# A change to a kernel

A Trainium2 kernel in Tile. Each change is traced through the code before it is run; then its result is given, and at the end why.

## The inputs

From the reference program:

~~~python
kernel_name = 'mk_cond_seq_d1_seqx_r2_beb6f3'
def setup_inputs(seed: int=0):
    np.random.seed(seed)
    _w = jnp.asarray
    def _rec_inputs():
        import jax
        import jax.numpy as jnp
        _rk = jax.random.key(seed)
        x = 1.648e-05 + 1 * jax.random.normal(jax.random.fold_in(_rk, 1), (2, 2048, 576), jnp.float32)
        _lenS = 2048 - jax.random.randint(jax.random.fold_in(_rk, 7), (2,), 0, max(1, 2048 // 4) + 1, jnp.int32)
        _lenS2 = 2048 - jax.random.randint(jax.random.fold_in(_rk, 8), (2,), 0, max(1, 2048 // 4) + 1, jnp.int32)
        cond_1152 = 0.00914911 + 1.00357 * jax.random.normal(jax.random.fold_in(_rk, 11), (2, 576), jnp.float32)
        return (x, cond_1152)
    x, cond_1152 = _rec_inputs()
    def _L0_cond_setup():
        import jax, jax.numpy as jnp
        import numpy as np
        HID = 576
        HEADS = 16
        HD = HID // HEADS
        MLP = int(HID * 4.0)
        def _ln(x, eps, gamma=None, beta=None):
            mu = jnp.mean(x, axis=-1, keepdims=True)
            var = jnp.mean(jnp.square(x - mu), axis=-1, keepdims=True)
            y = (x - mu) / jnp.sqrt(var + eps)
            if gamma is not None:
                y = y * gamma + beta
            return y
        key = jax.random.key(seed)
        ks = jax.random.split(key, 12)
        B, N, C = (8, 512, HID)
        s = lambda k, *sh: jax.random.normal(k, sh, dtype=jnp.float32) * 0.02
        return {'x': jax.random.normal(ks[0], (B, N, C), dtype=jnp.float32), 'c': jax.random.normal(ks[1], (B, C), dtype=jnp.float32), 'w_qkv': s(ks[2], C, 3 * C), 'b_qkv': jnp.zeros((3 * C,), jnp.float32), 'w_proj': s(ks[3], C, C), 'b_proj': jnp.zeros((C,), jnp.float32), 'qn_g': jnp.ones((HD,), jnp.float32), 'qn_b': jnp.zeros((HD,), jnp.float32), 'kn_g': jnp.ones((HD,), jnp.float32), 'kn_b': jnp.zeros((HD,), jnp.float32), 'w1': s(ks[4], C, MLP), 'b1': jnp.zeros((MLP,), jnp.float32), 'w2': s(ks[5], MLP, C), 'b2': jnp.zeros((C,), jnp.float32), 'w_ada': s(ks[6], C, 6 * C), 'b_ada': jnp.zeros((6 * C,), jnp.float32)}
    _L0_cond_all = _L0_cond_setup()
    _L0_cond_in = {k: v for k, v in _L0_cond_all.items() if k in ('w_qkv', 'b_qkv', 'w_proj', 'b_proj', 'qn_g', 'qn_b', 'kn_g', 'kn_b', 'w1', 'b1', 'w2', 'b2', 'w_ada', 'b_ada')}
    del _L0_cond_all
    return {'x': x, 'cond_1152': cond_1152, 'L0_cond_w_qkv': _L0_cond_in['w_qkv'], 'L0_cond_b_qkv': _L0_cond_in['b_qkv'], 'L0_cond_w_proj': _L0_cond_in['w_proj'], 'L0_cond_b_proj': _L0_cond_in['b_proj'], 'L0_cond_qn_g': _L0_cond_in['qn_g'], 'L0_cond_qn_b': _L0_cond_in['qn_b'], 'L0_cond_kn_g': _L0_cond_in['kn_g'], 'L0_cond_kn_b': _L0_cond_in['kn_b'], 'L0_cond_w1': _L0_cond_in['w1'], 'L0_cond_b1': _L0_cond_in['b1'], 'L0_cond_w2': _L0_cond_in['w2'], 'L0_cond_b2': _L0_cond_in['b2'], 'L0_cond_w_ada': _L0_cond_in['w_ada'], 'L0_cond_b_ada': _L0_cond_in['b_ada']}
~~~

## The kernel

This version passes the check below. Parts that the changes do not touch are left out, as marked.

~~~python
from contextlib import ExitStack, contextmanager
import concourse.bass as bass
import concourse.tile as tile
from concourse import mybir
from concourse.masks import make_identity
from concourse._compat import with_exitstack
F32 = mybir.dt.float32
F32R = mybir.dt.float32r
I32 = mybir.dt.int32
AF = mybir.ActivationFunctionType
ALU = mybir.AluOpType
AX = mybir.AxisListType
PSUM = bass.MemoryType.PSUM
P = 128
BOUND = 32.0
FULL = 4
NKC = FULL + 1
# ... lines 18 to 40 left out
):
    nc = tc.nc
    B, N, C = x.shape
    MLP = w1.shape[1]
    HD = qn_g.shape[0]
    H = C // HD
    NT = N // P
    NPAIR = H // 2
    HALF = C // 2
    BLK = 512
    NBLK = N // BLK
    TPB = BLK // P
    NF = MLP // P
    HV = HD + 1
    NQK = 2 * C // P
    SCALE = HD**-0.5
    const = ctx.enter_context(tc.tile_pool(name="const", bufs=1))
    dram = ctx.enter_context(tc.tile_pool(name="dram", bufs=1, space=bass.MemoryType.DRAM))
    psum = {}
    @contextmanager
    def psum_pools():
        with (
            tc.tile_pool(name="ps_s", bufs=3, space=PSUM) as psum["s"],
            tc.tile_pool(name="ps_a", bufs=1, space=PSUM) as psum["a"],
# ... lines 65 to 72 left out
    def opened(name, bufs=1, side="left"):
        stack = ExitStack()
        pool = stack.enter_context(tc.tile_pool(name=name, bufs=bufs, side=side, reuse_waits="tile"))
        return pool, stack.close
    def opened_psum(**bufs):
        stack = ExitStack()
        for n, count in bufs.items():
            psum[n] = stack.enter_context(
                tc.tile_pool(name=f"ps_{n}", bufs=count, space=PSUM, reuse_waits="tile")
# ... lines 82 to 91 left out
    def halves(ap):
        return ap.rearrange("p (a f) -> p a f", a=2)
# ... lines 94 to 102 left out
    with tc.tile_pool(name="bound", bufs=1, side="right") as bound:
# ... lines 104 to 114 left out
        product = bound.tile([1, 1], F32, name="product")
# ... lines 116 to 138 left out
        ps = bank()[:, :PART]
# ... lines 140 to 165 left out
        ps = ada_rows(was)
        rows = pool.tile([P, 384], F32, name="rows", bufs=1)
# ... lines 168 to 180 left out
        bb = pool.tile([P, 384], F32, name="rows", bufs=1)[:, :PART]
# ... lines 182 to 191 left out
        ps = ada_rows(was)
# ... lines 193 to 198 left out
    LATER = ((4, 3), (3, 2))
    gb_rows = const.tile([P, 2, 2], F32, name="gb_rows")
    gb_at = const.tile([P, 2, 2, 2], F32, name="gb_at")
    x_first = const.tile([P, C + 64], F32, name="x_first")
# ... lines 203 to 219 left out
    with psum_pools(), tc.tile_pool(name="ada", bufs=2) as ada:
        raw = ada.tile([P, NKC, B], F32, name="raw")
# ... lines 222 to 234 left out
        turned = s_tile()
# ... lines 236 to 271 left out
    def transposed(src, tail, apart=False):
        ps = s_tile()
        t4, t1 = ps[:, 0, :], (s_tile() if apart else ps)[:, 1, :]
        for k in range(FULL):
            nc.tensor.transpose(t4[:, k * P : (k + 1) * P], src[:, k * P : (k + 1) * P], ident)
        nc.tensor.transpose(t1[:, :P], tail, ident)
        return t4, t1
    def modulated(dst, src, which, b, apart=False):
        t4, t1 = transposed(*src, apart)
# ... lines 281 to 288 left out
    def part_tiles(pool, cols, **bufs):
        return (
            pool.tile([P, FULL, cols], F32, name="xnt", **bufs),
            pool.tile([P, 2, cols], F32R, name="xnt4", **bufs),
            pool.tile([P, P], F32, name="tail", bufs=1),
        )
    def affine(which, k, b):
        return dict(bias=mod[:, which, k, b : b + 1], scale=mod[:, which + 1, k, b : b + 1])
    def last_modulated(dst, cols, t1, which, b):
        _, parts, tail = dst
# ... lines 299 to 305 left out
    def weight_parts(dst, src):
        nc.vector.tensor_copy(dst[0:64], src)
        nc.vector.tensor_tensor(dst[64:128], src, dst[0:64].bitcast(F32), ALU.subtract)
# ... lines 309 to 325 left out
        parts = (whole, halved) if turn % 2 == 0 else (halved, whole)
        for part in parts:
            part(outs, stationary, moving, part is parts[0])
    def attention_inputs(b, qk, vt, vv):
        with tc.tile_pool(name=f"a1_{b}", bufs=1) as a1, tc.tile_pool(name=f"a2_{b}", bufs=3) as a2:
            wq = a1.tile([P, NKC, 3 * C], F32, name="wq")
            bq = a1.tile([P, 3 * C], F32, name="bq")
# ... lines 333 to 340 left out
                xnt = a2.tile([P, NKC, P], F32, name="xnt")
# ... lines 342 to 365 left out
                sums = a2.tile([P, 2, H], F32, name="sums")
# ... lines 367 to 371 left out
                sq = a2.tile([P, 2, H, HD], F32, name="sq", bufs=2)
                nc.scalar.activation(sq.rearrange("p w h d -> p w (h d)"), qk[:, :, t, :], AF.Square)
                var = a2.tile([P, 2, H], F32, name="var")
                nc.vector.tensor_reduce(var, sq, AX.X, ALU.add)
                nc.scalar.activation(var, var, AF.Sqrt, bias=eps5, scale=1.0 / HD)
                inv = a2.tile([P, 2, H], F32, name="inv")
# ... lines 378 to 387 left out
    def attention(b, qk, vt):
        with tc.tile_pool(name=f"b1_{b}", bufs=1) as b1p, tc.tile_pool(name=f"b2_{b}", bufs=2) as b2p:
# ... lines 390 to 397 left out
            def by_feature(n, p, blk, dst, g):
                st = stage[n, blk % 2]
                src = qk[:, 1 if n == "k" else 0, blk * TPB : (blk + 1) * TPB, p * 2 * HD : (p + 1) * 2 * HD]
                nc.gpsimd.tensor_copy(
                    st[:, :, :, 0:HD], src.rearrange("p t (h d) -> p t h d", d=HD)
                )
                tp = s_tile()[:, 0, :]
                for i in range(TPB):
                    nc.tensor.transpose(
                        tp[:, i * P : (i + 1) * P], st[:, i].rearrange("p h e -> p (h e)"), ident
                    )
                nc.vector.tensor_scalar(dst, tp, gains[g], biases[g], ALU.mult, ALU.add)
# ... lines 410 to 464 left out
                ot = b2p.tile([P, BLK], F32, name="ot")
# ... lines 466 to 470 left out
                inv = b2p.tile([P, TPB, 2], F32, name="inv")
# ... lines 472 to 486 left out
            for p in range(NPAIR):
                behind = None
                for s in range(steps):
                    qb, kc = divmod(s, NT)
# ... lines 491 to 501 left out
                    behind = (acc, pt, kc)
# ... lines 503 to 506 left out
    def projection(b, qk):
        with tc.tile_pool(name=f"c1_{b}", bufs=1) as c1, tc.tile_pool(name=f"c2_{b}", bufs=3) as c2:
            wp = c1.tile([P, NKC, C], F32, name="wp")
            load_rows(wp, w_proj)
            g1, gb1 = gate_rows(c1, 0, b), gate_rows(c1, 1, b)
            def by_feature(t):
                ott = c2.tile([P, NKC, P], F32, name="ott")
                tail = c2.tile([P, 2, 64], F32, name="tail")
                nc.gpsimd.tensor_copy(
                    tail, qk[:, 0, t, 512:576].unsqueeze(1).to_broadcast([P, 2, 64])
                )
                t4, t1 = transposed(qk[:, 0, t, 0:512], tail.rearrange("p a e -> p (a e)"))
                nc.scalar.copy(ott[:, 0:4, :].rearrange("p k n -> p (k n)"), t4)
                nc.scalar.copy(ott[:, 4, :], t1[:, :P])
                return ott
            ott = by_feature(0)
            for t in range(NT):
# ... lines 524 to 526 left out
                ahead = by_feature(t + 1) if t + 1 < NT else None
# ... lines 528 to 539 left out
    def block_of_any():
        gains_by_partition()
        with tc.tile_pool(name="ada_later", bufs=2) as ada:
            gates(ada_weights(ada, GATES[0]), gate_biases(ada, GATES[0], GATES[2]), *GATES[:2])
            later = feature_biases(ada, LATER[0], nc.sync)
            features(feature_rows(ada, ada_weights(ada, LATER[0]), later), LATER[1])
        with tc.tile_pool(name="qkv", bufs=1) as qkvp:
# ... lines 547 to 553 left out
        with tc.tile_pool(name="m1", bufs=1) as m1, tc.tile_pool(name="m2", bufs=2) as m2:
# ... lines 555 to 575 left out
                xnt = m2.tile([P, NKC, BLK], F32, name="xnt")
# ... lines 577 to 614 left out
    def head_rows(first, count=HD):
        at = first
        while at < first + count:
            n = min(P - at % P, first + count - at)
            yield at // P, at % P, at - first, n
# ... lines 620 to 635 stand in the diff
        qm = [kv.tile([P, BLK], F32, name="qm0"), None]
        ke = [kv.tile([P, N // 2], F32, name=f"ke{i}") for i in range(2)]
        qe = [kv.tile([P, BLK], F32, name=f"qe{i}") for i in range(2)]
# ... lines 639 to 645 stand in the diff
        low_k, low_q, sign_k, sign_q = (kv.tile([P, 1], F32, name=f"part{i}") for i in range(4))
        parts = ident.rearrange("p (r a b) -> p r a b", a=2, b=2)
        nc.vector.tensor_reduce(low_k, parts[:, :, 1, :], AX.XY, ALU.add)
        nc.vector.tensor_reduce(low_q, parts[:, :, :, 1], AX.XY, ALU.add)
        for low, sign in ((low_k, sign_k), (low_q, sign_q)):
            nc.vector.tensor_scalar(sign, low, -2.0, 1.0, ALU.mult, ALU.add)
# ... lines 652 to 655 left out
        def rows_taken(queue, main, ends, halves, first, src, dst):
            rest = HD - DIMS
            for c in halves:
                for h in range(2):
                    r0, f0 = 32 * (2 * c + h), first + h * HD
                    queue.dma_start(out=main[r0 : r0 + DIMS, dst], in_=qk_rows["dram"][f0 : f0 + DIMS, src(c)])
                    values = qk_rows["dram"][f0 + DIMS : f0 + HD, src(c)]
                    queue.dma_start(
# ... lines 664 to 671 stand in the diff
                at[0][0:DIMS, :].rearrange("p (i d) -> p i d", d=DIMS),
                ident[0:DIMS, 0:DIMS].unsqueeze(1).to_broadcast([DIMS, 4, DIMS]),
            )
            for i in range(4):
                nc.vector.tensor_copy(
                    at[1][DIMS : 2 * DIMS, 32 * i : 32 * i + 16].rearrange("p (d r) -> p d r", r=4),
                    ident[DIMS : 2 * DIMS, DIMS:HD].unsqueeze(2).to_broadcast([DIMS, 4, 4]),
                )
            ps = s_tile()[:, 0, 0:8]
            for i, sel in at.items():
                nc.tensor.matmul(
                    ps[:, 4 * i : 4 * i + 4], sel, gb_rows.rearrange("p i w -> p (i w)"), start=True, stop=True
                )
            nc.vector.tensor_copy(gb_at.rearrange("p e i w -> p (e i w)"), ps)
        def scaled(dst, part, rows, w, of_ends=0):
            gain, bias = (gb_at[rows, of_ends, i, w : w + 1] for i in range(2))
            nc.vector.tensor_scalar(dst, part, gain, bias, ALU.mult, ALU.add)
        def parted(ends, rows, w):
            low, sign = ((low_q, sign_q), (low_k, sign_k))[w]
            n = min(ends.shape[1], BLK)
            for c0 in range(0, ends.shape[1], n):
                part, up, value = ends[rows, c0 : c0 + n], high[rows, :n], ended[rows, :n]
# ... lines 694 to 698 left out
        def take_k(p):
# ... lines 700 to 705 left out
            full = slice(0, P)
# ... lines 707 to 711 left out
        def take_k_block(t0, t1):
            c, k0 = divmod(t0 * P, N // 2)
            dst, rows = slice(k0, k0 + (t1 - t0) * P), slice(64 * c, 64 * c + 64)
            rows_taken(nc.sync, km[0], ke[0], (c,), C, lambda c: slice(t0 * P, t1 * P), dst)
            def made():
                scaled(km[0][rows, dst], km[0][rows, dst], rows, 1)
                parted(ke[0][:, dst], rows, 1)
            return made
        def take_q(p, qb):
            i, full = qb % 2, slice(0, P)
            src = lambda c: slice(qb * BLK, (qb + 1) * BLK)
            rows_taken(nc.sync, qm[i], qe[i], range(2), p * 2 * HD, src, slice(0, BLK))
            return [lambda: scaled(qm[i], qm[i], full, 0), lambda: parted(qe[i], full, 0)]
        def last_chunk(dst, w, groups, f):
# ... lines 726 to 750 stand in the diff
            queue.dma_start(out=xt[:, :C], in_=src)
            return xt
        def tile_normed(xt):
            return rows_normed(xs["pool"], xt)
        SQ = 32
        def tile_turned(xt, queue):
            rows_normed(xs["pool"], xt, repeated=False)
# ... lines 758 to 764 stand in the diff
            by_square = turned.rearrange("(k d) (g j) -> g d k j", d=SQ, j=SQ)
            for g in range(P // SQ):
                queue.dma_start(
                    out=by_square[g], in_=squares[g * SQ : (g + 1) * SQ, :].rearrange("p (k j) -> p k j", j=SQ)
                )
            return turned
        def turned_loaded(dst, cols, turned, queue):
            full, parts, _ = dst
            queue.dma_start(out=full[:, :, cols], in_=turned[0:512, :].rearrange("(k p) n -> p k n", p=P))
            for r0 in (0, 64):
                queue.dma_start(out=parts[r0 : r0 + 64, 1, cols].bitcast(F32), in_=turned[512:576, :])
        def turned_modulated(dst, cols, which, b):
            full, parts, _ = dst
            for k in range(FULL):
# ... lines 779 to 864 stand in the diff
                    for k in range(FULL) if 0 in steps else ():
                        nc.tensor.matmul(out_a, full[:, k, :], wq[:, k, f], start=k == 0, stop=False)
# ... lines 867 to 876 stand in the diff
                        vv[:, t, :, 0:HD].rearrange("p (a h) d -> p a h d", a=2),
                        ps[:, :, :HALF].rearrange(heads, d=HD),
# ... lines 879 to 935 stand in the diff
                i, j = p % 2, qb % 2
                pts = []
                for k0 in (2 * g * P, (2 * g + 1) * P):
                    keys = slice(k0, k0 + P)
                    banks = [bank() for _ in range(4)]
# ... lines 941 to 966 left out
            def finish(p, qb, ot):
                den = pool.tile([P, BLK], F32, name="den")
                for h in range(2):
                    sums = den_dram[b, p, qb, h, :]
                    nc.sync.dma_start(out=sums.unsqueeze(0), in_=ot[64 * h + HD : 64 * h + HD + 1, :])
                    nc.sync.dma_start(out=den[64 * h : 64 * h + 64, :], in_=sums.partition_broadcast(64))
                def divided():
                    nc.vector.reciprocal(den, den)
                    nc.vector.tensor_tensor(ot, ot, den, ALU.mult)
                    cols = slice(qb * BLK, (qb + 1) * BLK)
                    for h in range(2):
# ... lines 978 to 996 stand in the diff
                    if bg == 0:
                        ot = pool.tile([P, BLK], F32, name="ot", bufs=2)
                        nc.vector.tensor_copy(ot, acc)
                    else:
                        nc.vector.tensor_tensor(ot, acc, ot, ALU.add)
# ... lines 1002 to 1008 left out
                behind = (p, qb, g, pts)
            for do in [do for group in later for do in group]:
                do()
        def output_weights(b):
            pool, close = opened("wp", side="right")
            wp = pool.tile([P, FULL, C], F32, name="wp")
            wp4 = pool.tile([P, 1, HALF], F32, name="wp4")
# ... lines 1016 to 1022 stand in the diff
            rstd = xs["pool"].tile([P, len(tiles)], F32, name="rstds", bufs=1)
            def load(i):
                xt, src, _ = tiles[i]
                not_sooner(xt)
                nc.gpsimd.dma_start(out=xt, in_=src)
# ... lines 1028 to 1031 left out
            def turn():
                nc.scalar.activation(rstd, mv[:, :, 1], AF.Sqrt, bias=eps6)
                nc.vector.reciprocal(rstd, rstd)
                turned = []
# ... lines 1036 to 1040 left out
        def residual_begun(b, t):
# ... lines 1042 to 1046 left out
            if t > 0:
                rows = spare[(t - 1) % 2]
                nc.gpsimd.tensor_tensor(rows, rows, spare[2], ALU.add)
                nc.gpsimd.dma_start(out=x1_dram[b, (t - 1) * P : t * P, :], in_=rows)
        def outputs(b, weights, between, scratch, turned_of=lambda t: None):
            wp, wp4, g1, pool = weights
# ... lines 1053 to 1057 left out
            def evicted(ts):
                for t in ts:
                    product = pool.tile([P, C], F32, name="product", bufs=2)
                    nc.vector.tensor_tensor(halves(product), tiles[t % 4][:, :, :HALF], halves(g1), ALU.mult)
                    products.append((t, product))
            def summed():
# ... lines 1064 to 1067 left out
                begun = []
                while products:
                    t, product = products.pop(0)
# ... lines 1071 to 1084 left out
            for t0 in range(0, NT, 4):
                tiles, sums = [], []
                for t in range(t0, t0 + 4):
                    if t < t0 + 2:
                        placed(t)
                    ps = s_tile()
# ... lines 1091 to 1097 stand in the diff
                        whole(*sums[-1], True)
                summed()
                for i, sum_ in enumerate(sums):
                    halved(*sum_, i >= 2)
                evicted((t0, t0 + 1))
                placed(t0 + 2)
                summed()
                whole(*sums[2], False)
                evicted((t0 + 2,))
                placed(t0 + 3)
                whole(*sums[3], False)
# ... lines 1109 to 1134 stand in the diff
                opening["gates"] = gate_biases(opening["ada"], GATES[0], GATES[2])
            def ada_gates():
                gates(opening["was"], opening["gates"], *GATES[:2])
                opening["was"] = ada_weights(opening["ada"], LATER[0])
                opening["biases"] = feature_biases(opening["ada"], LATER[0], nc.sync)
            def ada_feature_rows():
                opening["rows"] = feature_rows(opening["ada"], opening["was"], opening["biases"])
            def ada_features():
                features(opening["rows"], LATER[1])
                opening["close"]()
# ... lines 1145 to 1158 stand in the diff
                        opening["begun"][0](i)
                def rows_turned():
                    opening["turned"] = opening["begun"][2]()
                hooks |= {(7, 1, 1): rows_opened, (None, None, None): rows_turned}
                hooks |= {
                    (7, 2 + i // NG, i % NG): lambda i=i: opening["begun"][1](i) for i in range(len(begun))
# ... lines 1165 to 1173 left out
                engines={mybir.EngineType.DVE, mybir.EngineType.Pool, mybir.EngineType.Activation}
            ):
                attend(b, att, hooks)
            close_att()
            close_psum()
# ... lines 1179 to 1194 stand in the diff
        PAIR = 2 * P
        NB = B * NBLK
        NPART = BLK // PAIR
        gelus = [dram.tile([NPART, P, NF, PAIR], F32, name=f"gelu{n}") for n in range(NB)]
        mx, close_mx = opened("mx")
        xnts = [
# ... lines 1201 to 1203 left out
                mx.tile([P, P], F32, name=f"tail{i}"),
            )
            for i in range(2)
        ]
        mw, close_mw = opened("mw")
# ... lines 1209 to 1218 stand in the diff
                in_=w1[k * PAIR : (k + 1) * PAIR, f * MH : (f + 1) * MH].rearrange("(k p) f -> p k f", p=P),
            )
        nc.scalar.dma_start(out=last_rows, in_=w1[512:576, :].rearrange("p (a f) -> p a f", a=2))
        for j in range(TPB + 1):
            n, t = divmod(j, TPB)
            turned_loaded(xnts[n], slice(t * P, (t + 1) * P), first[j], nc.sync)
        left, right = last_rows[:, 0], last_rows[:, 1]
# ... lines 1226 to 1241 left out
        between = {}
        for j in range(TPB + 1):
            n, i = divmod(j, TPB)
            between.setdefault(2 * j + 6, []).append(
                lambda n=n, i=i: turned_modulated(xnts[n], slice(i * P, (i + 1) * P), 2, 0)
            )
        for i, t in enumerate((6, 8, 10, 12)):
            between.setdefault(t, []).append(weight_sums[i])
# ... lines 1250 to 1258 stand in the diff
        close_psum()
        close_xs = token_tiles(3)
        m2, close_m2 = opened("m2", side="right")
        ws = {m: m2.tile([P, HF, HALF], F32, name=f"ws{m}") for m in (2, 5, 3, 4, 6, 7)}
        hidden = [m2.tile([P, NF, PAIR], F32, name="hidden0")]
# ... lines 1264 to 1316 left out
        def gelu_stored(n, f, side):
# ... lines 1318 to 1329 left out
            for i in range(2):
                part = cs[:, 2 * i : 2 * i + 2, :]
# ... lines 1332 to 1334 left out
        def ahead(job):
            n, f = divmod(job, HF)
            def at(**offsets):
# ... lines 1338 to 1342 left out
            for what, todo in at(turn=-2, read=0, modulate=1, load=-5):
                m, i = todo
                block, cols = xnts[m % 2], slice(i * P, (i + 1) * P)
# ... lines 1346 to 1392 left out
        for close in (close_m1, close_mw, close_mx):
# ... lines 1394 to 1480 left out
        for close in (close_psum, close_hs, close_m2, close_xs):
# ... lines 1482 to 1489 left out
def kernel(**inputs):
# ... lines 1491 to 1507 left out
    for name, a in laid_out.items():
        a = _np.ascontiguousarray(a)
        arrays[f"in_{name}_dram"] = a
        args.append(nc.dram_tensor(f"in_{name}_dram", a.shape, _mybir.dt.from_np(a.dtype), kind="ExternalInput").ap())
    args.append(nc.dram_tensor("out_0_dram", given["x"].shape, _mybir.dt.float32, kind="ExternalOutput").ap())
# ... lines 1513 to 1516 left out
~~~

## The check

Each version is built for the chip and then run in the instruction-level simulator with its race detector on. The run must end, and the outputs must be finite and agree with the reference within bounds. A version can fail by a data race, a semaphore race, a deadlock, NaN or inf, wrong values, a read of memory that it has not written, or a refusal by the build. The simulator fills memory that was never written with NaN and refuses most reads of bytes that still belong to an earlier tile. Tile gives a tile its slot at its first write; tiles of one tag take their slots in the order in which the code first writes them, while other ready work may be reordered; a deadlock over slots is found when the kernel is built. The race detector takes semaphore waits and drains, with what follows from them, as order. Queue order serves between TensorE's matmuls and transposes, except in the row-tile case below; on another engine it does not order a compute instruction's write after an earlier compute instruction's read, whatever the distance. It also counts as data races, when nothing orders them, two engines on one PSUM bank and 32-partition quadrant, reads included; two matmuls from different row tiles of one tiling mode into one bank and quadrant; and two Pool instructions in which different Q7 cores both read or both write the same 16 partitions, the cores being counted from each operand's start partition. A wait on an engine's compute instruction covers its earlier compute instructions. Most reads of SBUF or PSUM bytes last written under another tensor's name are refused, padding included.

## Change 1, to the kernel above

~~~diff
--- before.py
+++ after.py
@@ -620,16 +620,21 @@
             at += n
     def block_of_small():
         xs = {}
-        def token_tiles(count, width=C):
+        def token_tiles(count, width=C, squares=1):
             pool, close = opened("xs", side="right")
             more = [pool.tile([P, width], F32, name=f"xt{i}") for i in range(count - 1)]
-            xs.update(pool=pool, tiles=[*more, x_first])
+            xs.update(pool=pool, tiles=[*more, x_first], squares=squares)
             return close
-        close_xs = token_tiles(3, C + 64)
-        outs, close_outs = opened("outs", side="right")
-        qo = outs.tile([P, NKC, N], F32, name="qo")
+        close_xs = token_tiles(3, C + 64, 2)
+        held, spare = {}, []
+        def outs_opened():
+            outs, close = opened("outs", side="right")
+            held["qo"] = outs.tile([P, NKC, N], F32, name="qo")
+            held["spare"] = outs.tile([P, 11, C], F32, name="spare")
+            spare[:] = [held["spare"][:, i, :] for i in range(11)]
+            nc.gpsimd.memset(held["spare"][0:1, :, 0:1], 0.0)
+            return close
         kv, close_kv = opened("kv")
-        kr = kv.tile([P, NQK - NKC, N], F32, name="kr")
         vt = kv.tile([P, NT * H * HV + 64 - HV], F32, name="vt")
         vv = vt[:, 0 : NT * H * HV].rearrange("p (t h e) -> p t h e", t=NT, h=H)
         km = [kv.tile([P, N // 2], F32, name="km0"), None]
@@ -639,7 +644,7 @@
         for t in (*ke, *qe):
             nc.gpsimd.memset(t, 0.0)
         high = kv.tile([P, BLK], F32R, name="high")
-        ended = kr[:, 3, 1280 : 1280 + BLK]
+        ended = kv.tile([P, BLK], F32, name="ended")
         met = kv.tile([1, 1], F32, name="met")
         def not_sooner(there):
             nc.vector.tensor_copy(met, there[0:1, 0:1])
@@ -664,8 +669,8 @@
                         out=ends[r0 : r0 + 4 * rest, dst],
                         in_=values.unsqueeze(1).to_broadcast([rest, 4, values.shape[1]]),
                     )
-        def gains_by_row():
-            at = {i: kr[:, i, 2 * C : 2 * C + P] for i in range(2)}
+        def gains_by_row(work):
+            at = {i: work.tile([P, P], F32, name=f"sel{i}") for i in range(2)}
             for sel in at.values():
                 nc.gpsimd.memset(sel, 0.0)
             nc.vector.tensor_copy(
@@ -726,25 +731,62 @@
             src = w[512:576, :].rearrange("p (g a f) -> p g a f", g=groups, a=2)
             for a in range(2):
                 nc.sync.dma_start(out=dst[64 * a : 64 * a + 64, :, :], in_=src[:, :, a, :])
-        def input_weights(then=lambda t: None):
+        def centred(part):
+            heads = part.rearrange("p k (h d) -> p k h d", d=HD)
+            sums = xs["pool"].tile([P, FULL, H], F32, name="sums", bufs=1)[: part.shape[0], : part.shape[1], : heads.shape[2]]
+            nc.vector.tensor_reduce(sums, heads, AX.X, ALU.add)
+            nc.vector.tensor_scalar_mul(sums, sums, 1.0 / HD)
+            nc.vector.tensor_tensor(heads, heads, sums.unsqueeze(3).to_broadcast([*heads.shape]), ALU.subtract)
+        saved = {}
+        def weight_tiles():
             pool, close = opened("wq")
             wq = pool.tile([P, FULL, 3 * C], F32, name="wq")
             wq4 = pool.tile([P, 3 * C], F32R, name="wq4")
             bq = pool.tile([P, 3 * C], F32, name="bq")
-            for f0, n in ((0, HALF), (HALF, HALF), (C, C), (2 * C, C)):
+            return pool, (wq, wq4, bq), close
+        def first_weights(then):
+            pool, (wq, wq4, bq), close = weight_tiles()
+            raw = pool.tile([64, 3 * C], F32, name="raw_rows")
+            def columns(f0, n):
                 f = slice(f0, f0 + n)
                 nc.sync.dma_start(out=wq[:, :, f], in_=w_qkv[0:512, f].rearrange("(k p) f -> p k f", p=P))
-                if f0 == HALF:
-                    for w in (slice(0, C), slice(C, 3 * C)):
-                        nc.sync.dma_start(out=bq[0:64, w], in_=w_qkv[512:576, w])
-                    for w in range(3):
-                        w = slice(w * C, (w + 1) * C)
-                        weight_parts(wq4[:, w], bq[0:64, w])
-                if f0 == C:
-                    then(1)
-                    nc.sync.dma_start(out=bq, in_=b_qkv.partition_broadcast(P))
-                    then(2)
-            return (wq, wq4, bq), close
+            columns(2 * C, HALF)
+            nc.sync.dma_start(out=raw, in_=w_qkv[512:576, :])
+            columns(2 * C + HALF, HALF)
+            then(1)
+            columns(0, HALF)
+            then(2)
+            columns(HALF, HALF)
+            nc.sync.dma_start(out=bq, in_=b_qkv.partition_broadcast(P))
+            columns(C, HALF)
+            columns(C + HALF, HALF)
+            def made(w):
+                part = slice(w * C, (w + 1) * C)
+                if w < 2:
+                    for a in range(2):
+                        centred(wq[:, :, w * C + a * HALF : w * C + (a + 1) * HALF])
+                    centred(raw[:, part].unsqueeze(1))
+                weight_parts(wq4[:, part], raw[:, part])
+            def bias_made():
+                for w in range(2):
+                    centred(bq[:, w * C : (w + 1) * C].unsqueeze(1))
+            def kept():
+                saved["wq"] = dram.tile([P, FULL, 2 * C], F32, name="wq_kept")
+                saved["wq4"] = dram.tile([P, 3 * C], F32, name="wq4_kept")
+                saved["bq"] = dram.tile([3 * C], F32, name="bq_kept")
+                nc.sync.dma_start(out=saved["wq"], in_=wq[:, :, 0 : 2 * C])
+                nc.sync.dma_start(out=saved["wq4"], in_=wq4.bitcast(F32))
+                nc.sync.dma_start(out=saved["bq"].unsqueeze(0), in_=bq[0:1, :])
+            return (wq, wq4, bq), close, (made, bias_made, kept)
+        def kept_weights():
+            _, (wq, wq4, bq), close = weight_tiles()
+            nc.sync.dma_start(out=wq[:, :, 0 : 2 * C], in_=saved["wq"])
+            nc.sync.dma_start(out=wq4.bitcast(F32), in_=saved["wq4"])
+            nc.sync.dma_start(out=bq, in_=saved["bq"].partition_broadcast(P))
+            nc.sync.dma_start(
+                out=wq[:, :, 2 * C :], in_=w_qkv[0:512, 2 * C :].rearrange("(k p) f -> p k f", p=P)
+            )
+            return (wq, wq4, bq), close, None
         def tile_loaded(src, queue):
             xt = xs["tiles"].pop(0)
             xs["tiles"].append(xt)
@@ -758,7 +800,7 @@
             return squares_turned(xt, queue)
         def squares_turned(xt, queue, squares=None):
             if squares is None:
-                squares = xs["pool"].tile([P, C], F32, name="squares", bufs=1)
+                squares = xs["pool"].tile([P, C], F32, name="squares", bufs=xs["squares"])
             nc.vector.transpose(squares, xt[:, :C])
             xs["count"] = xs.get("count", 0) + 1
             turned = dram.tile([C, P], F32, name=f"turned{xs['count']}")
@@ -779,86 +821,67 @@
                 part = full[:, k, cols]
                 nc.scalar.activation(part, part, AF.Identity, **affine(which, k, b))
             last_modulated(dst, cols, parts[:, 1, cols].bitcast(F32), which, b)
-        def input_turned(b, t, queue):
-            return tile_turned(tile_loaded(x[b, t * P : (t + 1) * P, :], queue), queue)
         def input_loaded(turned, queue):
-            xnt = part_tiles(xs["pool"], P, bufs=2)
+            xnt = part_tiles(xs["pool"], P, bufs=3)
             turned_loaded(xnt, slice(0, P), turned, queue)
             return xnt
         def input_modulated(b, xnt):
             turned_modulated(xnt, slice(0, P), 0, b)
             return xnt
         def second_by_feature(rows):
-            xnt = part_tiles(xs["pool"], P, bufs=2)
-            t4, t1 = transposed(*rows, True)
+            xnt = part_tiles(xs["pool"], P, bufs=3)
+            t4, t1 = transposed(*rows)
             modulated_parts(xnt, slice(0, P), t4, t1[:, :P], 0, 0)
             return xnt
         def first_modulated():
-            xnt = part_tiles(xs["pool"], P, bufs=2)
+            xnt = part_tiles(xs["pool"], P, bufs=3)
             modulated_parts(xnt, slice(0, P), x_first[:, :512], x_first[:, 512:], 0, 0)
             return xnt
-        def inputs(b, weights, work, xnt, rows, loaded):
+        def inputs(b, weights, making, work, xnts, turned, loaded):
             wq, wq4, bq = weights
-            normed, squares, taken = {}, {}, []
+            both, squares, taken = {}, {}, []
             key_tiles = (0, 4, 8, 12, 14, 16)
-            def centred(both, w0=0, w1=2):
-                part = both[:, w0 * C : w1 * C]
-                heads = part.rearrange("p (h d) -> p h d", d=HD)
-                n = (w1 - w0) * H
-                sums = work.tile([P, 2 * H], F32, name="sums", bufs=2)
-                nc.vector.tensor_reduce(sums[:, :n], heads, AX.X, ALU.add)
-                nc.vector.tensor_scalar_mul(sums[:, :n], sums[:, :n], 1.0 / HD)
-                nc.vector.tensor_tensor(
-                    heads, heads, sums[:, :n].unsqueeze(2).to_broadcast([P, n, HD]), ALU.subtract
-                )
-                if w0 == 0:
-                    squares["sq"] = kr[:, 3, 0 : 2 * C]
-                nc.scalar.activation(squares["sq"][:, w0 * C : w1 * C], part, AF.Square)
-            def head_scale(t, both, parts=((0, 2),)):
-                var = work.tile([P, 2 * H], F32, name="var")
-                for w0, w1 in parts:
-                    nc.vector.tensor_reduce(
-                        var[:, w0 * H : w1 * H],
-                        squares["sq"][:, w0 * C : w1 * C].rearrange("p (h d) -> p h d", d=HD),
-                        AX.X,
-                        ALU.add,
-                    )
+            def squared(t, w0=0, w1=2):
+                if squares.get("t") != t:
+                    squares.update(t=t, sq=work.tile([P, 2 * C], F32, name="sq", bufs=1))
+                part = slice(w0 * C, w1 * C)
+                nc.scalar.activation(squares["sq"][:, part], both[t][:, part], AF.Square)
+            def head_scale(t, w0=0, w1=2):
+                n, part = (w1 - w0) * H, slice(w0 * C, w1 * C)
+                var = work.tile([P, 2 * H], F32, name="var", bufs=2)[:, :n]
+                nc.vector.tensor_reduce(
+                    var, squares["sq"][:, part].rearrange("p (h d) -> p h d", d=HD), AX.X, ALU.add
+                )
                 nc.scalar.activation(var, var, AF.Sqrt, bias=eps5, scale=1.0 / HD)
-                inv = work.tile([P, 2 * H], F32, name="inv")
+                inv = work.tile([P, 2 * H], F32, name="inv", bufs=2)[:, :n]
                 nc.vector.reciprocal(inv, var)
-                heads = both.rearrange("p (h d) -> p h d", d=HD)
-                nc.gpsimd.tensor_tensor(
-                    heads, heads, inv.unsqueeze(2).to_broadcast([P, 2 * H, HD]), ALU.mult
-                )
-                normed[t] = both
+                heads = both[t][:, part].rearrange("p (h d) -> p h d", d=HD)
+                nc.gpsimd.tensor_tensor(heads, heads, inv.unsqueeze(2).to_broadcast([P, n, HD]), ALU.mult)
             qk_rows["dram"] = dram.tile([2 * C, N], F32, name=f"qk{b}")
             by_square = qk_rows["dram"].rearrange("(k d) (t g j) -> t g d k j", d=SQ, g=P // SQ, j=SQ)
-            def by_feature(t):
-                begun = [*taken]
-                taken.clear()
-                squares = kr[:, t % 3, 0 : 2 * C]
-                nc.vector.transpose(squares, normed[t])
+            NSQ = C // SQ
+            def by_feature(t, w0=0, w1=2, ready=True):
+                begun = [*taken] if ready else []
+                if ready:
+                    taken.clear()
+                part = slice(w0 * C, w1 * C)
+                turned_qk = work.tile([P, 2 * C], F32, name="turned_qk", bufs=2)
+                nc.vector.transpose(turned_qk[:, part], both[t][:, part])
                 for g in range(P // SQ):
                     nc.sync.dma_start(
-                        out=by_square[t, g], in_=squares[g * SQ : (g + 1) * SQ, :].rearrange("p (k j) -> p k j", j=SQ)
+                        out=by_square[t, g][:, w0 * NSQ : w1 * NSQ, :],
+                        in_=turned_qk[g * SQ : (g + 1) * SQ, part].rearrange("p (k j) -> p k j", j=SQ),
                     )
                 for do in begun:
                     do()
-                if t == TPB - 1:
+                if t == TPB - 1 and w0 == 0:
                     taken.extend(take_q(0, 0))
-                if t + 1 in key_tiles:
+                if t + 1 in key_tiles and w1 == 2:
                     i = key_tiles.index(t + 1)
                     taken.append(take_k_block(*key_tiles[i - 1 : i + 1]))
-            def last():
-                by_feature(NT - 1)
-                left = [*taken]
-                taken.clear()
-                return left
-            def next_rows(t):
-                return tile_turned(loaded.pop(0), nc.gpsimd) if loaded else input_turned(b, t, nc.gpsimd)
-            def product(w, xnt, ps=None, steps=(0, 1)):
+            def product(w, t, ps=None, steps=(0, 1)):
                 ps = ps or s_tile()
-                full, parts, _ = xnt
+                full, parts, _ = xnts[t]
                 for a in range(2):
                     f = slice(w * C + a * HALF, w * C + (a + 1) * HALF)
                     out_a = ps[:, a, :HALF]
@@ -867,10 +890,15 @@
                     for i in range(2) if 1 in steps else ():
                         nc.tensor.matmul(out_a, parts[:, i, :], wq4[:, f], start=False, stop=i == 1)
                 return ps
-            def biased(w, ps, t, both):
+            def two_steps(w, t):
+                ps = product(w, t, None, (0,))
+                return product(w, t, ps, (1,))
+            def biased(w, ps, t):
                 bias = halves(bq[:, w * C : (w + 1) * C])
                 if w < 2:
-                    nc.vector.tensor_tensor(halves(both[:, w * C : (w + 1) * C]), ps[:, :, :HALF], bias, ALU.add)
+                    if t not in both:
+                        both[t] = work.tile([P, 2 * C], F32, name="both", bufs=4)
+                    nc.vector.tensor_tensor(halves(both[t][:, w * C : (w + 1) * C]), ps[:, :, :HALF], bias, ALU.add)
                 else:
                     heads = "p a (h d) -> p a h d"
                     nc.vector.tensor_tensor(
@@ -879,57 +907,74 @@
                         bias.rearrange(heads, d=HD),
                         ALU.add,
                     )
+            def begun(t):
+                if t + 4 < NT:
+                    loaded[t + 4] = tile_loaded(x[b, (t + 4) * P : (t + 5) * P, :], nc.gpsimd)
+                if t + 2 < NT and t + 2 not in xnts:
+                    xnts[t + 2] = input_loaded(turned.pop(t + 2), nc.gpsimd)
+            def turned_ahead(t):
+                if t + 3 < NT:
+                    turned[t + 3] = tile_turned(loaded.pop(t + 3), nc.gpsimd)
+            def modulated_ahead(t):
+                if t + 1 < NT and t + 1 not in modulated:
+                    input_modulated(b, xnts[t + 1])
+            modulated = {0}
+            done = 0
             if b == 0:
-                rows = tile_normed(loaded.pop(0))
-            before = None
-            for t in range(NT - 2):
-                both = work.tile([P, 2 * C], F32, name="both", bufs=3)
-                turning = b == t == 0
-                if turning:
-                    q, k = (product(w, xnt, None, (0,)) for w in range(2))
-                    for w, ps in enumerate((q, k)):
-                        product(w, xnt, ps, (1,))
-                    ahead = second_by_feature(rows)
-                else:
-                    ahead = input_loaded(rows, nc.gpsimd)
-                    q = product(0, xnt)
-                    k = product(1, xnt)
-                    input_modulated(b, ahead)
-                biased(0, q, t, both)
-                rows = next_rows(t + 2)
-                biased(1, k, t, both)
+                made, bias_made, kept = making
+                done, modulated = 3, {0, 1, 2}
+                made(2)
+                rows = {t: tile_normed(loaded.pop(t)) for t in (1, 2)}
+                vs = {0: two_steps(2, 0)}
+                biased(2, vs[0], 0)
+                made(0)
+                xnts[1] = second_by_feature(rows[1])
+                v = product(2, 1)
+                biased(2, v, 1)
+                xnts[2] = second_by_feature(rows[2])
+                made(1)
+                v = product(2, 2)
+                biased(2, v, 2)
+                bias_made()
+                for t in range(done):
+                    q = two_steps(0, t) if t == 0 else product(0, t)
+                    biased(0, q, t)
+            for t in range(NT - 1):
+                begun(t)
+                if t >= done:
+                    q = product(0, t)
+                k = product(1, t)
+                if t >= done:
+                    biased(0, q, t)
+                turned_ahead(t)
+                biased(1, k, t)
                 if t > 0:
-                    head_scale(t - 1, before)
-                v = product(2, xnt)
-                biased(2, v, t, both)
-                if b == 0 and t == 1:
-                    gains_by_row()
+                    head_scale(t - 1)
+                if t >= done:
+                    v = product(2, t)
+                    biased(2, v, t)
+                if b == 0 and t == 2:
+                    gains_by_row(work)
+                    kept()
                 if t >= 2:
                     by_feature(t - 2)
-                centred(both)
-                before, xnt = both, ahead
-            for t in range(NT - 2, NT):
-                both = work.tile([P, 2 * C], F32, name="both", bufs=3)
-                if t + 1 < NT:
-                    ahead = input_loaded(rows, nc.gpsimd)
-                for w in range(3):
-                    ps = product(w, xnt)
-                    biased(w, ps, t, both)
-                    if w == 0:
-                        head_scale(t - 1, before)
-                    if w == (1 if t % 2 == 0 else 0):
-                        if t + 1 < NT:
-                            input_modulated(b, ahead)
-                        by_feature(t - 2)
-                    if t == NT - 1 and w < 2:
-                        centred(both, w, w + 1)
-                    if t == NT - 1 and w == 1:
-                        head_scale(t, both, ((0, 1), (1, 2)))
-                if t + 1 < NT:
-                    centred(both)
-                before, xnt = both, ahead
-            by_feature(NT - 2)
-            return last
+                squared(t)
+                modulated_ahead(t)
+            t = NT - 1
+            k, q, v = (product(w, t) for w in (1, 0, 2))
+            head_scale(t - 1)
+            by_feature(t - 2)
+            biased(1, k, t)
+            squared(t, 1, 2)
+            by_feature(t - 1)
+            head_scale(t, 1, 2)
+            by_feature(t, 1, 2)
+            biased(0, q, t)
+            squared(t, 0, 1)
+            biased(2, v, t)
+            head_scale(t, 0, 1)
+            by_feature(t, 0, 1, ready=False)
+            return taken
         NG = NT // 4
         def attend(b, pool, hooks):
             def scores(p, qb, g):
@@ -978,19 +1023,19 @@
                         for c, row, d, n in head_rows((2 * p + h) * HD):
                             for r in (row,) if c < FULL else (row, row + 64):
                                 nc.sync.dma_start(
-                                    out=qo[r : r + n, c, cols], in_=ot[64 * h + d : 64 * h + d + n, :]
+                                    out=held["qo"][r : r + n, c, cols], in_=ot[64 * h + d : 64 * h + d + n, :]
                                 )
                 return divided
             steps = [(p, qb, g) for p in range(NPAIR) for qb in range(NBLK) for g in range(NG)]
-            behind, later = None, [[] for _ in range(7)]
+            behind, later = None, [[] for _ in range(13)]
             for p, qb, g in [*steps, (None, None, None)]:
                 pts = None if p is None else scores(p, qb, g)
                 if g == 0 and (p, qb) != (NPAIR - 1, NBLK - 1):
                     for i, do in enumerate(take_q(*((p, qb + 1) if qb + 1 < NBLK else (p + 1, 0)))):
                         later[1 + i].append(do)
-                if g == 1 and qb == 1 and p + 1 < NPAIR:
+                if g == 1 and qb == 0 and p + 1 < NPAIR:
                     for i, do in enumerate(take_k(p + 1)):
-                        later[4 + i].append(do)
+                        later[3 + NG * i].append(do)
                 if behind is not None:
                     bp, bqb, bg, bpts = behind
                     acc = values(bp, bpts)
@@ -1016,7 +1061,6 @@
             nc.sync.dma_start(out=wp, in_=w_proj[0:512, :].rearrange("(k p) f -> p k f", p=P))
             last_chunk(wp4, w_proj, 1, HALF)
             return (wp, wp4, gate_rows(pool, 0, b), pool), close
-        spare = [kr[:, c, a * 640 : a * 640 + C] for c in range(4) for a in range(3)][:11]
         def rows_begun(tiles):
             st = xs["pool"].tile([P, 2, 6], F32, name="st", bufs=2)
             mv = xs["pool"].tile([P, len(tiles), 2], F32, name="mvs", bufs=1)
@@ -1091,7 +1135,7 @@
                     tiles.append(ps)
                     sums.append((
                         [ps[:, a, :HALF] for a in range(2)],
-                        lambda k, a, t=t: qo[:, k, t * P : (t + 1) * P],
+                        lambda k, a, t=t: held["qo"][:, k, t * P : (t + 1) * P],
                         lambda k, a: wp[:, k, a * HALF : (a + 1) * HALF] if k < FULL else wp4[:, 0, :],
                     ))
                     if t < t0 + 2:
@@ -1109,26 +1153,24 @@
                 evicted((t0 + 3,))
             summed()
         close_psum = opened_psum(s=4)
-        xnt = first_modulated()
-        rows, loaded = None, []
-        weights, close_weights = input_weights(
-            lambda t: loaded.append(tile_loaded(x[0, t * P : (t + 1) * P, :], nc.sync))
-        )
+        xnts, turned, loaded = {0: first_modulated()}, {}, {}
+        def row_loaded(t, queue=nc.sync):
+            loaded[t] = tile_loaded(x[0, t * P : (t + 1) * P, :], queue)
+        weights, close_weights, making = first_weights(row_loaded)
+        row_loaded(3, nc.gpsimd)
         for b in range(B):
             work, close_work = opened("work", side="right")
             with tc.manual_schedule(engines={mybir.EngineType.DVE}):
-                last_inputs = inputs(b, weights, work, xnt, rows, loaded)
+                left = inputs(b, weights, making, work, xnts, turned, loaded)
             close_weights()
+            close_work()
+            close_outs = outs_opened()
             att, close_att = opened("att")
             close_psum()
             close_psum = opened_psum(b=8)
             km[1] = att.tile([P, N // 2], F32, name="km1")
             qm[1] = att.tile([P, BLK], F32, name="qm1")
             opening = {}
-            def last_inputs_done():
-                left = last_inputs()
-                close_work()
-                return left
             def ada_opened():
                 opening["ada"], opening["close"] = opened("ada_later", 2, side="right")
                 opening["was"] = ada_weights(opening["ada"], GATES[0])
@@ -1145,14 +1187,14 @@
             def output_opened():
                 opening["wp"] = output_weights(b)
             hooks = {
-                (0, 0, 0): last_inputs_done,
+                (0, 0, 0): lambda: left,
                 (4, 0, 1): output_opened,
             }
             hooks |= {
                 (3 + t // NBLK, t % NBLK, 3): lambda t=t: residual_begun(b, t) for t in range(NT + 1)
             }
             if b + 1 < B:
-                begun = [(spare[9 + t], x[b + 1, t * P : (t + 1) * P, :], spare[7 + t]) for t in range(2)]
+                begun = [(spare[5 + t], x[b + 1, t * P : (t + 1) * P, :], spare[8 + t]) for t in range(3)]
                 def rows_opened():
                     opening["begun"] = rows_begun(begun)
                     for i in range(len(begun)):
@@ -1179,16 +1221,18 @@
             close_psum = opened_psum(s=4)
             wp, close_wp = opening["wp"]
             if b + 1 < B:
-                weights, close_weights = input_weights()
-                first_turned, rows = opening["turned"]
-                xnt = input_loaded(first_turned, nc.sync)
+                weights, close_weights, making = kept_weights()
+                xnts = {t: input_loaded(opening["turned"][t], nc.sync) for t in range(2)}
+                turned, loaded = {2: opening["turned"][2]}, {}
                 first = []
                 def turned_of(t):
                     squares = spare[8 + t % 3]
                     return (lambda x1: first.append(squares_turned(x1, nc.gpsimd, squares))) if t <= TPB else None
                 with tc.manual_schedule(engines={mybir.EngineType.DVE}):
-                    outputs(b, wp, {12: [lambda: input_modulated(b + 1, xnt)]}, spare[:8], turned_of)
+                    outputs(b, wp, {12: [lambda: input_modulated(b + 1, xnts[0])]}, spare[:8], turned_of)
+                loaded[3] = tile_loaded(x[b + 1, 3 * P : 4 * P, :], nc.gpsimd)
                 close_wp()
+                close_outs()
         close_kv()
         HF = NF // 2
         MH = MLP // 2
@@ -1209,10 +1253,7 @@
         wb = mw.tile([P, 7, 2, MH], F32, name="wb")
         slot = {1: 0, 2: 2, 3: 3, 4: 6, 5: 4, 6: 5, 7: 1}
         wr = [mw.tile([P, MH], F32R, name=f"wr{i}") for i in range(3)]
-        scratch, close_scratch = opened("scratch")
-        x1_rows = [scratch.tile([P, C], F32, name=f"x1_{i}") for i in range(9)]
-        rows4, close_rows4 = opened("rows4")
-        last_rows = rows4.tile([64, 2, MH], F32, name="last_rows")
+        last_rows = held["spare"][0:64, 7:11, :].rearrange("p (a i) c -> p a (i c)", a=2)
         for i, (k, f) in enumerate(((0, 0), (0, 1), (1, 0), (1, 1))):
             nc.scalar.dma_start(
                 out=wb[:, i],
@@ -1250,9 +1291,7 @@
             between.setdefault(t + 1, []).append(last_parts[i])
         in_order = tc.manual_schedule(engines={mybir.EngineType.DVE})
         in_order.__enter__()
-        outputs(B - 1, wp, between, x1_rows)
-        close_rows4()
-        close_scratch()
+        outputs(B - 1, wp, between, spare[:7])
         close_wp()
         close_outs()
         close_xs()
~~~

### Trace

1. Hunks, in order.
- `token_tiles` gains `squares`. `qo` and a new `spare` [P,11,576] move into `outs_opened`, a right-side pool opened per batch, with a memset of `spare[0:1,:,0:1]`. `kr` is removed.
- `ended` becomes its own `kv` tile [P,512].
- `gains_by_row` takes `sel0`, `sel1` [P,128] from `work`.
- `centred` now works on weights, `raw_rows` [64,1728] and `bq`. `kept` saves them to three DRAM tiles, and `kept_weights` reloads them.
- Tag `squares` gets `bufs=xs["squares"]`.
- `xnt`/`xnt4` go to 3 slots. `second_by_feature` uses one PSUM tile for `t4` and `t1`.
- `inputs` is rewritten: tags `sq` (1 slot), `var`, `inv`, `turned_qk` (2 each), `both` (4), dicts `loaded`, `turned`, `xnts`.
- `attend`: `held["qo"]`, `later` of 13, `take_k` at `qb == 0`.
- Batch loop: pools `work`/`outs` reordered, three begun tiles in `spare[5..10]`.
- MLP opening: `last_rows` is `spare[0:64,7:11]`, scratch is `spare[:7]`.

2. Algebra. Subtracting each head's column mean from the weight rows and the bias equals centring the product. `centred` slices: `wq[:, :, 288 columns]` gives heads [128,4,8,36] and sums [128,4,8]; `raw` gives [64,1,16,36]; `bq` gives [128,1,16,36]. All fit `sums` [P,4,16], and all inputs start at partition 0 on VectorE in SBUF. `made(w)` precedes the first `product(w, ·)` for w = 2, 0, 1, and `bias_made()` precedes `biased(0, q, 0)`. `kept()` at t=2 follows all four calls. Values hold.

3. Does the float32r tile `wq4` get a legal reload? The line is `nc.sync.dma_start(out=wq4.bitcast(F32), in_=saved["wq4"])`. The Trainium skill, "DMA: Bandwidth & Descriptors", states that a cast needs the GpSimd queue and that a float32r destination always casts. Here both sides are viewed as F32, so no cast is asked of the sync queue. All 128×1728 elements were written by `weight_parts` for w = 0..2 before saving. Whether a matmul may read float32r bytes that a DMA wrote through an F32 view, the Trainium skill does not say; this stays an open build risk.

4. Rotation of the three `xt` tiles, batch 0. The list starts `[xt0, xt1, x_first]`. Tile 1 goes to xt0, tile 2 to xt1. `row_loaded(3, nc.gpsimd)` takes `x_first`, whose reader `first_modulated()` is traced one line earlier. `begun(0)` loads tile 4 into xt0, after `second_by_feature(rows[1])`. t=0: `turned_ahead` consumes tile 3 (x_first). t=1: tile 5 into xt1, tile 4 consumed. t=2: tile 6 into x_first, tile 5 consumed. t=11: tile 15 loaded, consumed at t=12. A tile is reloaded two trips after it is consumed, so nothing is overwritten early. Batch 1 loads tile 3 after `outputs` and follows the same pattern.

5. Dict keys. Batch 0: `begun(0)` skips since 2 is in `xnts`; `begun(1)` pops `turned[3]`, set at t=0. `begun(13)` pops `turned[15]`, set at t=12. `modulated_ahead` skips 1 and 2, and modulates 3..15 once each. Batch 1: `xnts` holds 0 and 1, `begun(0)` pops `turned[2]`, tile 0 is modulated at hook 12 of `outputs`, tile 1 at t=0. Each tile is modulated once before its products.

6. Can the 3 `xnt` slots deadlock? Batch 0 holds tiles 0, 1, 2. `begun(1)` writes tile 3 and needs tile 0's slot; its last reader is `product(1, 0)` at t=0, traced earlier. In general tile t+2 takes the slot of t−1, last read in trip t−1. Batch 1's tiles 0 and 1 reuse the slots of batch 0's tiles 13 and 14, long read. No cycle.

7. `both`, 4 slots. `both[t]` is last read by `by_feature(t)` in trip t+2. `both[3]` takes the free fourth slot. `both[4]`, first written at t=4, needs `both[0]`, released at t=2. In the tail `both[15]` needs `both[11]`, released at t=13. On the manually ordered VectorE each releasing transpose comes before the waiting write.

8. `sq`, one slot. `squared(t)` on ScalarE needs the slot after the reduce in `head_scale(t-1)`, traced earlier in the same trip. Tail: `head_scale(14)` precedes `squared(15,1,2)`; `squared(15,0,1)` reuses that tile since `squares["t"] == 15`. Each `head_scale(15,·)` reads only the half just squared. `by_feature(15,1,2)` transposes and stores columns 576:1152, `by_square` rows 18:36, matching shapes [32,18,32].

9. PSUM `s=4`, two banks per tile. The opening of batch 0 holds at most one product plus one transposed tile at a time. The tail holds k, q, v plus v of t=14, already read by `biased(2, v, 14)`: 4 slots suffice. `gains_by_row` adds one tile beside k at t=2. With `apart` off, `t4` is `ps[:, 0, :]` and `t1` is `ps[:, 1, :]`, 512 fp32 each, so separate banks; full 128-row transposes involve no row tiles.

10. Reads of `qk_rows["dram"]`. `take_q(0,0)` at `by_feature(3)` reads q columns 0:512, stored by tiles 0..3. The last `take_k_block(14,16)` is issued in `by_feature(15,1,2)`, after the k stores of tiles 14 and 15. Its `made` stays in `taken` because the final call has `ready=False`, is returned as `left`, and is handed over by hook (0,0,0) to run one step later; those keys are first used at g=3. `gb_at` is written at t=2, before the first `scaled` in `by_feature(4)`.

11. Does the earlier `take_k(p+1)` overwrite keys in use? `i = p % 2` selects alternate buffers; the other buffer's readers belong to p−1 and are traced earlier. With NG=4, `later[3 + 4*i]` allows i ≤ 2, index 11 of 13, which matches the new length. Index 11 from (qb 0, g 1) runs about 11 steps later, before the 15 steps left to p+1. The body of `take_k` is left out.

12. `spare`. It is a fresh tile per batch, so each row needs a write first. `residual_begun` uses rows 0..2; its writing lines are left out. `begun` loads rows 5..7 by DMA and turns them into 8..10 at the final hook, before `outputs` uses `spare[:8]` and squares 8..10, all within one tile under Tile's tracking. `last_rows` is [64,2,1152] = rows 7..10 with MH=1152, written whole by DMA before use, and disjoint from `spare[:7]`. How `outputs` indexes its scratch (9, then 8, now 7) is left out. `close_outs()` runs once per batch.

13. Space, bytes per partition. Removed `kr`: 4×8192=32768. `kv` ≈ 37996 + 3×4096 + 5×2048 ≈ 60.6k. Input phase: weights 27648+3×6912=48384; `work` 18432+4608+9216+1024+512=33792; `xs` ≈ 5120+4608+9216+~1.5k; `outs` closed, where before it was open. About 163k plus `const`. During batch 0's `outputs`: kv 60.6k, weights 41472, `outs` 40960+25344, `wp` ≈ 19k, `xs` 20k ≈ 207k, against roughly 213k less `const`. The old version held 32768−2048 more in `kv` and 25344 less in `outs`, a net fall of 5376, against growth in `xs` of 2304+3072+256=5632. Net growth is about 256 bytes; `const` is left out, so the total cannot be formed. In the MLP opening 9 scratch tiles and `last_rows` (29952) go, while 25344+5632 arrive: about 1k more.

14. Weighing. No printed line gives a certain fault. Open risks, in order of meeting: space in the two phases of step 13, the F32-view reload of `wq4`, and scratch of 7 rows. The riskiest new access is tile 3 loaded over `x_first`, closed by `xnts ... = {0: first_modulated()}` being traced before `row_loaded(3, nc.gpsimd)`. The version is expected to pass, with a build refusal as the likeliest alternative.

Verdict before the run: it passes the check (chance of passing: 62 in 100).

### Result

The version passed the check. It also gave the right result on a Trainium2 chip.

## Why change 1 passed

A near version read memory that it had not written, or went out of bounds:

~~~text
RuntimeError: Attempt to read data for sbuf tensor spare_1771 (id: 265) accessed memory that's potentially conflicting with
  - both_1719 (line 899, id: 255)
~~~

From that version to this one:

~~~diff
--- before.py
+++ after.py
@@ -633,4 +633,5 @@
             held["spare"] = outs.tile([P, 11, C], F32, name="spare")
             spare[:] = [held["spare"][:, i, :] for i in range(11)]
+            nc.gpsimd.memset(held["spare"][0:1, :, 0:1], 0.0)
             return close
         kv, close_kv = opened("kv")
~~~

The weakest place is the first access to the new `spare` tile. `outs_opened()` follows `close_work()` and both pools are on the right side, so `spare` lies over bytes last written as `both`. In `rows_begun`, `load` calls `not_sooner(xt)` before its DMA, and `not_sooner` reads `there[0:1, 0:1]`. In batch 0 `xt` is `spare[5]`, `spare[6]`, `spare[7]`, and no printed line fills these rows before that DMA.

The rule comes from the check and the message, not from a skill page: most reads of bytes last written under another tile's name are refused. `nc.gpsimd.memset(held["spare"][0:1, :, 0:1], 0.0)` writes partition 0, column 0 of all 11 rows, the very element that `not_sooner` reads.

Without that line the near version was refused for reading `spare_1771` over `both_1719`. The message names no instruction. The reader is likely this `tensor_copy` into `met`; the left-out lines of `residual_begun` may hold an earlier one.

In the earlier kernel the same read fell on `spare[9]` and `spare[10]`, views of `kr[:, 3]` starting at columns 0 and 640. The Square into `kr[:, 3, 0 : 2 * C]` (1152 columns) had already written the first element of both under the name `kr`.

No printed line reads `met`, so the stale value would likely be harmless on a chip (not run).

The trace in hindsight. The trace reached the outcome without the deciding line. Step 12 asked who first writes each row of `spare` and answered "loads rows 5..7 by DMA". It missed that `not_sooner(xt)` reads element [0, 0] earlier and that the memset listed in step 1 covers it. Step 14's "riskiest new access is tile 3 loaded over `x_first`" misranks: the near run points to a read of `spare`.

The counts in steps 4 to 11 and 13 mostly recount correctly, with these exceptions. In step 4, `first_modulated()` stands four lines before `row_loaded(3, nc.gpsimd)`, not one, though the order holds. In step 13, the printed lines do not give `wp` ≈ 19k. In step 12, "9, then 8, now 7" is no sequence: the first batch's call takes `spare[:8]` in both versions, and only the last call went from 9 tiles to 7. The result settles the doubts on space, the F32-view reload of `wq4` and the 7-row scratch. Steps 9, 11, 12 and 13 rested partly on left-out lines (`s_tile`, `take_k`, `residual_begun`, `const`).

To carry over. When scratch views of an already written tile are replaced by a fresh tile over a just-closed pool, find the first access to each view, including one-element reads such as `not_sooner`. Match any tiny memset in the change against those reads.
